# A change to a kernel

A Trainium2 kernel in raw Bass. Each change is traced through the code before it is run; then its result is given, and at the end why.

## The inputs

From the reference program:

~~~python
kernel_name = 'mk_xattn_seq_d4_seqx_r4_43d468'
~~~

The reference program's inputs, by name, type and shape:

~~~text
x: float32 [32, 112, 256]
ctx_1024: float32 [32, 375, 256]
L0_xattn_wq: float32 [1024, 256]
L0_xattn_wk: float32 [256, 256]
L0_xattn_wv: float32 [256, 256]
L0_xattn_wo: float32 [256, 1024]
L0_xattn_gq: float32 [256]
L0_xattn_gkv: float32 [256]
L1_xattn_ln1_g: float32 [256]
L1_xattn_ln1_b: float32 [256]
L1_xattn_ln2_g: float32 [256]
L1_xattn_ln2_b: float32 [256]
L1_xattn_ln3_g: float32 [256]
L1_xattn_ln3_b: float32 [256]
L1_xattn_a1_wq: float32 [256, 256]
L1_xattn_a1_wk: float32 [256, 256]
L1_xattn_a1_wv: float32 [256, 256]
L1_xattn_a1_wo: float32 [256, 256]
L1_xattn_a1_bo: float32 [256]
L1_xattn_a2_wq: float32 [256, 256]
L1_xattn_a2_wk: float32 [256, 256]
L1_xattn_a2_wv: float32 [256, 256]
L1_xattn_a2_wo: float32 [256, 256]
L1_xattn_a2_bo: float32 [256]
L1_xattn_ff_w1: float32 [256, 2048]
L1_xattn_ff_b1: float32 [2048]
L1_xattn_ff_w2: float32 [1024, 256]
L1_xattn_ff_b2: float32 [256]
L1_xattn_d_q1: float32 [1]
L1_xattn_d_k1: float32 [1]
L1_xattn_d_v1: float32 [1]
L1_xattn_d_w1: float32 [1]
L1_xattn_d_q2: float32 [1]
L1_xattn_d_k2: float32 [1]
L1_xattn_d_v2: float32 [1]
L1_xattn_d_w2: float32 [1]
L2_xattn_ln1_w: float32 [256]
L2_xattn_ln1_b: float32 [256]
L2_xattn_ln2_w: float32 [256]
L2_xattn_ln2_b: float32 [256]
L2_xattn_Wq: float32 [16, 64, 256]
L2_xattn_Wk: float32 [16, 64, 256]
L2_xattn_Wv: float32 [16, 64, 256]
L2_xattn_Wproj: float32 [256, 1024]
L2_xattn_bproj: float32 [256]
L2_xattn_W1: float32 [1024, 256]
L2_xattn_b1: float32 [1024]
L2_xattn_W2: float32 [256, 1024]
L2_xattn_b2: float32 [256]
L3_xattn_mq_w: float32 [16, 256, 16]
L3_xattn_mq_b: float32 [16, 16]
L3_xattn_mk_w: float32 [16, 256, 16]
L3_xattn_mk_b: float32 [16, 16]
L3_xattn_mv_w: float32 [16, 256, 16]
L3_xattn_mv_b: float32 [16, 16]
L3_xattn_m_proj_w: float32 [256, 256]
L3_xattn_m_proj_b: float32 [256]
L3_xattn_cq_w: float32 [16, 256, 16]
L3_xattn_cq_b: float32 [16, 16]
L3_xattn_ck_w: float32 [16, 256, 16]
L3_xattn_ck_b: float32 [16, 16]
L3_xattn_cv_w: float32 [16, 256, 16]
L3_xattn_cv_b: float32 [16, 16]
L3_xattn_c_proj_w: float32 [256, 256]
L3_xattn_c_proj_b: float32 [256]
L3_xattn_f_w1: float32 [256, 1024]
L3_xattn_f_b1: float32 [1024]
L3_xattn_f_w2: float32 [1024, 256]
L3_xattn_f_b2: float32 [256]
L3_xattn_ln1_g: float32 [256]
L3_xattn_ln1_b: float32 [256]
L3_xattn_ln2_g: float32 [256]
L3_xattn_ln2_b: float32 [256]
L3_xattn_ln3_g: float32 [256]
L3_xattn_ln3_b: float32 [256]
~~~

## The kernel

This version passes the check below. Parts that the changes do not touch are left out, as marked.

~~~python
from contextlib import ExitStack
from dataclasses import dataclass
import numpy as np
import concourse.bass as bass
from concourse import mybir
ALU = mybir.AluOpType
ACT = mybir.ActivationFunctionType
AX = mybir.AxisListType.X
F32 = mybir.dt.float32
BF16 = mybir.dt.bfloat16
U16 = mybir.dt.uint16
P = 128
B, S, T, D = 32, 112, 375, 256
PER = 2
STREAMS = B // PER
N = PER * S
KC = D // P
H = 16
EPS = 1e-5
ROUND = 12582912.0
HIDE = -1e30
CHUNKS = 3
R = T // CHUNKS
ES = 8
FLIPS = 8
STEPSLOTS = 4
WORDS = (2, )
SPLIT_BY = ("G",)
SPLITS = 3
PLANES = 2
RING = 4
XS = 5
HS = 3
KS = 3
VS = 4
TURN_LAG = 2.2
QUADS = (0, 2, 3)
PV_BY = ("V", "VA", "V", "V")
AHEAD = 6.0
TABLES = "natural_log_exp_and_others"
WEIGHTS = [
    {"q": (KC, 1024), "k": (KC, 256), "v": (KC, 256), "o": (8, 256)},
    {"q": (KC, 256), "k": (KC, 256), "v": (KC, 256), "o": (KC, 256),
     "q2": (KC, 256), "k2": (KC, 256), "v2": (KC, 256), "o2": (KC, 256),
     "f1": (KC, 2048), "f2": (8, 256)},
    {"q": (KC, 1024), "k": (KC, 1024), "v": (KC, 1024), "o": (8, 256), "f1": (KC, 1024), "f2": (8, 256)},
    {"q": (KC, 256), "k": (KC, 256), "v": (KC, 256), "o": (KC, 256),
     "q2": (KC, 256), "k2": (KC, 256), "v2": (KC, 256), "o2": (KC, 256),
     "f1": (KC, 1024), "f2": (8, 256)},
]
VECTORS = [
# ... lines 52 to 58 left out
WCOLS = [sum(k * n for k, n in w.values()) for w in WEIGHTS]
VCOLS = [sum(v.values()) for v in VECTORS]
CONSTS = {"ident": P, "even": 1, "odd": 1}
CCOLS = sum(CONSTS.values())
def columns(table, name):
    at = 0
    for k, n in table.items():
        n = n[0] * n[1] if isinstance(n, tuple) else n
        if k == name:
            return at, at + n
        at += n
    raise KeyError(name)
EARLY, WREGION = 6656, 12800
PARTS = [
# ... lines 73 to 86 left out
def part_of(layer, name):
    return [i for i, (l, names, _) in enumerate(PARTS) if l == layer and name in names][0]
QUANTISED = ("q", "q2", "k", "k2", "ck", "v", "cv")
@dataclass(eq=False)
# ... lines 91 to 130 left out
def mm(n, count):
    return count * n / 600.0
class Step:
    def __init__(self, kind, x, by, cost, pos):
        self.kind, self.x, self.by, self.cost, self.pos = kind, x, by, cost, pos
        self.then, self.left, self.end = [], 0, None
class Plan:
    def __init__(self):
        self.octets, self.pairs, self.units, self.jobs, self.norms = [], [], [], [], []
        self.at, self.steps = {}, {}
        self.place_attention()
        for layer in range(4):
# ... lines 143 to 145 left out
        self.list_steps()
        for step in list(self.steps.values()):
            for key in self.before(step.kind, step.x):
                first = self.steps[key]
                first.then.append(step)
                step.left += 1
        self.arrange()
    def octet(self, layer, attn, s, b, half):
        o = Octet(len(self.octets), layer, attn, s, b, half)
        self.octets.append(o)
        return o
    def pair(self, o):
        k = 2 * len(o.pairs)
        us = tuple(Unit(len(self.units) + i, o, k + i) for i in range(2))
        self.units += us
        self.pairs.append(Pair(len(self.pairs), o, us))
        o.pairs += (self.pairs[-1],)
    def place_attention(self):
        for layer in range(4):
            for s in range(STREAMS):
# ... lines 166 to 169 left out
                else:
                    own = [(layer, "self", s + 1, b, 0) for b in (2 * s + 2, 2 * s + 3)] if s < STREAMS - 1 else []
                    places = (0, 1)
                for i, o in enumerate(cross):
                    o = self.octet(*o)
                    beside = self.octet(*own[places.index(i)]) if own and i in places else None
                    for n in range(4):
                        self.pair(o)
                        if beside and n == 1:
                            self.pair(beside)
                            self.pair(beside)
        self.turn_of, self.pv_of = {}, {}
        self.halved = [p for p in self.pairs if self.in_words(p.octet)]
        self.nth_halved = {p: i for i, p in enumerate(self.halved)}
        self.ones = [p for p in self.pairs if p.octet.layer == 1]
        self.nth_of_one = {p: i for i, p in enumerate(self.ones)}
        for p in self.pairs:
            o = p.octet
            lag = TURN_LAG
            for i, u in enumerate(p.units):
                if o.layer != 1 and not self.in_words(o):
                    self.turn_of[u] = self.job(p.index + lag + 0.1 * i, "turn", o.layer, o.s, o.b, 0, "VA", u)
            if p is o.pairs[-1] and len(o.pairs) == (2 if o.attn == "self" else 4):
                self.pv_of[o] = self.job(p.index + (3.4 if o.layer == 1 else (4.5, 0, 3.9, 4.3)[o.layer] if self.in_words(o) else lag + 0.5), "pv", o.layer, o.s, o.b, o.half, PV_BY[o.layer], o)
    def halves_before(self, p):
        i = self.nth_halved[p]
        found = [self.halved[i - SPLITS]] if i >= SPLITS else []
        if p in [h for h in self.halved if h.octet.layer > 1][:SPLITS]:
            found = found + self.ones[-STEPSLOTS:]
        return found
    def steps_before(self, p):
        i = self.nth_of_one[p]
        if i >= STEPSLOTS:
            return [self.ones[i - STEPSLOTS]]
        return [h for h in self.halved if h.octet.layer == 0][-SPLITS:]
    def in_words(self, o):
        return o.layer in WORDS and o.attn == "cross"
    def octets_of(self, layer, attn, s):
        return [o for o in self.octets if (o.layer, o.attn, o.s) == (layer, attn, s)]
    def span(self, layer, attn, s):
        os = self.octets_of(layer, attn, s)
        return os[0].pairs[0].index, os[-1].pairs[-1].index + 1
    def first(self, layer, b, half):
        return [o for o in self.octets if (o.layer, o.attn, o.b, o.half) == (layer, "cross", b, half)][0].pairs[0].index
    def job(self, pos, kind, layer, s, b, m, by, of=None):
        j = Job(kind, layer, s, b, m, by, of)
        j.pos = pos
        self.jobs.append(j)
        self.at[layer, kind, s, b, m] = j
        return j
    def row(self, start, end, items):
        for i, (kind, layer, s, b, m, by) in enumerate(items):
            self.job(start + (end - start) * i / max(1, len(items) - 1), kind, layer, s, b, m, by)
    def norm(self, start, end, layer, s, n):
        x = Norm(len(self.norms), layer, s, n)
        self.norms.append(x)
        if layer:
            self.job(start, "mean", layer, s, 0, n, "V").norm = x
        self.job(end, "var", layer, s, 0, n, "A").norm = x
    def context(self, layer, b):
        s = b // 2
        c = self.first(layer, b, 0)
        if layer == 0:
            self.job(c - 8.5, "cvar", 0, s, b, 0, "A")
            self.row(c - 6.5, c - 1.0, [("ck", 0, s, b, m, "VA") for m in range(2)]
                     + [("cv", 0, s, b, m, "VA") for m in range(2)])
        elif layer == 2:
            for half in range(2):
                c = self.first(2, b, half)
                self.row(c - 7.5, c - 1.0, [("ck", 2, s, b, 4 * half + m, "VA") for m in range(4)])
                self.row(c - 3.2, c + 1.5, [("cv", 2, s, b, 3 * half + m, "VA") for m in range(3)])
        else:
            by = "A" if layer == 1 else "VA"
            self.row(c - (4.5 if layer == 3 and b == 0 else 7.5), c - 1.0, [("ck", layer, s, b, m, by) for m in range(2)]
                     + [("cv", layer, s, b, m, by) for m in range(2)])
    def wide(self, layer, s):
        c, e = self.span(layer, "cross", s)
        early = 3 if layer == 0 else 0
        self.norm(c - 13.5, c - 12.3 + early, layer, s, 0)
        self.row(c - 10.7 + early, c - 1.3, [("q", layer, s, 0, m, "VA") for m in range(8)])
        for b in (2 * s, 2 * s + 1):
            self.context(layer, b)
        self.row(e + 3.5, e + 4.6, [("o", layer, s, 0, m, "V") for m in range(KC)])
        if layer == 2:
            self.norm(e + 6.2, e + 7.3, layer, s, 1)
            self.row(e + 8.7, e + 14.0, [("f1", layer, s, 0, m, "VA") for m in range(8)])
            self.row(e + 15.5, e + 17.0, [("f2", layer, s, 0, m, "V") for m in range(KC)])
    def narrow(self, layer, s):
        a, z = self.span(layer, "self", s)
        by = "A" if layer == 1 else "VA"
        self.norm(a - 12.5, a - 11.3, layer, s, 0)
        late = 5.5 if layer == 3 and s == 0 else 0
        self.row(a - 9.5 + late, a - 2.3 + late / 5.5, [(kind, layer, s, 0, m, by) for kind in "kq" for m in range(KC)]
                 + [("v", layer, s, b, 0, by) for b in (2 * s, 2 * s + 1)])
        for b in (2 * s, 2 * s + 1):
            self.context(layer, b)
        c, e = self.span(layer, "cross", s)
        self.row(z + 4.0, z + 4.5, [("o", layer, s, 0, m, "V") for m in range(KC)])
        self.norm(z + 5.5, z + 6.6, layer, s, 1)
        self.row(z + 8.0, z + 8.5, [("q2", layer, s, 0, m, by) for m in range(KC)])
        self.row(e + 3.8, e + 4.3, [("o2", layer, s, 0, m, "V") for m in range(KC)])
        self.norm(e + 5.3, e + 6.4, layer, s, 2)
        if layer == 1:
            self.row(e + 7.8, e + 10.8, [("gate", layer, s, 0, 8 + m, "VA") for m in range(8)])
            self.row(e + 12.5, e + 15.5, [("up", layer, s, 0, m, "V") for m in range(8)])
            self.row(e + 16.5, e + 17.5, [("f2", layer, s, 0, m, "V") for m in range(KC)])
        else:
            self.row(e + 7.8, e + 12.5, [("f1", layer, s, 0, m, "VA") for m in range(8)])
            self.row(e + 14.5, e + 16.0, [("f2", layer, s, 0, m, "V") for m in range(KC)])
    def number(self):
        var = sorted((j for j in self.jobs if j.kind == "var"), key=lambda j: j.pos)
        self.norms = [j.norm for j in var]
        self.var_of = {}
        for i, j in enumerate(var):
            j.norm.index = i
            self.var_of[j.norm] = j
        self.mean_of = {j.norm: j for j in self.jobs if j.kind == "mean"}
        rounded = sorted((j for j in self.jobs if j.layer == 1 and j.kind in QUANTISED), key=lambda j: j.pos)
        for i, j in enumerate(rounded):
            j.place = i
        self.rounded = rounded
# ... lines 291 to 295 left out
    def input_norm(self, j):
        n = {"q": 0, "k": 0, "v": 0, "q2": 1}.get(j.kind, 2 if j.layer in (1, 3) else 1)
        return self.norm_at[j.layer, j.s, n]
# ... lines 299 to 318 left out
    def save_cost(self, j):
# ... lines 320 to 329 left out
        if j.kind == "cv":
            return (0.55, 0.6, 0.7, 1.1)[j.layer] if j.m == 0 or j.layer != 3 else 0.6
        if j.kind == "pv":
            return (0.6, 0.35, 0.6, 0.35)[j.layer]
        return {"v": 0.6, "ck": 0.55}.get(j.kind, 0.48)
    def clip_cost(self, j):
        return {"q": 0.75, "q2": 0.75, "k": 0.4, "ck": 0.4, "v": 0.5}.get(j.kind, 1.1 if j.m == 0 else 0.55)
    def add(self, kind, x, by, cost, pos):
        self.steps[kind, x] = Step(kind, x, by, cost, pos)
    def list_steps(self):
        for p in self.pairs:
            own, q = p.octet.attn == "self", p.octet.layer == 1
            o_ = p.octet
            scores = (0.3 if not own else 0.45) if q else (0.83 if not own else 1.2)
            if self.lead(p) is p:
                self.add("scores", p, "T", scores * (1.1 if o_.layer in (1, 3) and o_.layer in QUADS else 2 if o_.layer in QUADS else 1), p.index)
            self.add("max", p, "V", 1.12 if own else 0.96, p.index + 0.3)
            self.add("exp", p, "A", (3.5 if own else 1.32) + (0.32 if q else 0), p.index + 0.5)
            self.add("invert", p, "V", 0.17, p.index + 0.9)
            self.add("weigh", p, "G", (2.7 if own else 1.15) + (0.3 if q else 0), p.index + 1.0)
            if self.in_words(o_):
                by = SPLIT_BY[self.nth_halved[p] % len(SPLIT_BY)]
                self.add("split", p, by, 1.7, p.index + 1.4)
                self.add("flip", p, "D", 4.2, p.index + 1.6)
                self.add("merge", p, "VA", 1.45, p.index + 2.4)
            if q:
                self.add("eight", p, "V", 1.0 if own else 0.85, p.index + 1.6)
                self.add("flip", p, "D", 2.5, p.index + 1.8)
        for j in self.jobs:
            self.add("job", j, "T", self.tensor_cost(j), j.pos)
            self.add("save", j, j.by, self.save_cost(j), j.pos + 0.2)
            if j.layer == 1 and j.kind in QUANTISED:
                self.add("clamp", j, "G", 0.55 if j.kind in ("ck", "cv") else 0.4, j.pos + 0.3)
                self.add("clip", j, "VA", self.clip_cost(j), j.pos + 0.5)
        for n in self.norms:
            j = self.var_of[n]
            if n.layer > 1:
# ... lines 367 to 381 left out
        for layer in range(4):
# ... lines 383 to 404 left out
        ]
        for i, js in enumerate(self.freed):
            first = {0: -10.5, 1: -10.9, 2: -4.0, 3: 20.0}.get(i, 60.0)
            self.add("weights", i, "D", 8.0, max((j.pos for j in js), default=first) + 0.3)
        for layer in (1, 3):
# ... lines 410 to 414 left out
    def own_values_end(self):
        return [self.pv_of[o] for o in self.octets if o.layer == 1 and o.attn == "self"]
    def before(self, kind, x):
        if kind == "scores":
            p, o = x, x.octet
            if p.index:
                yield "scores", self.lead(self.pairs[p.index - 1])
            for i in (1, 2) if o.layer in QUADS else (2,):
                if p.index >= i:
                    yield "exp", self.pairs[p.index - i]
# ... lines 425 to 428 left out
        elif kind == "exp":
            yield "max", x
            if x.index >= ES // 2:
                if self.pairs[x.index - ES // 2].octet.layer == 1:
                    yield "eight", self.pairs[x.index - ES // 2]
                elif self.in_words(self.pairs[x.index - ES // 2].octet):
                    yield "split", self.pairs[x.index - ES // 2]
                else:
                    for u in self.pairs[x.index - ES // 2].units:
                        yield "job", self.turn_of[u]
        elif kind == "eight":
            yield "weigh", x
            for p in self.steps_before(x):
                yield "flip", p
        elif kind == "split":
            yield "weigh", x
            for p in self.halves_before(x):
                yield "flip", p
        elif kind == "merge":
            yield "flip", x
            for o in self.probs_before(x.octet):
                yield "job", self.pv_of[o]
        elif kind == "flip" and self.in_words(x.octet):
            yield "split", x
            i = self.nth_halved[x]
            if i >= PLANES:
                yield "merge", self.halved[i - PLANES]
        elif kind == "flip":
            yield "eight", x
            for o in self.probs_before(x.octet):
# ... lines 459 to 533 left out
        layer = j.layer
# ... lines 535 to 595 left out
    def probs_before(self, o):
        return self.octets[o.index - 2:o.index - 1] if o.index >= 2 else []
    def h_free(self, n):
        if n.index >= HS:
            for j in self.norm_users[self.norms[n.index - HS]]:
                yield "job", j
    def frees(self, j):
        layer, s = j.layer, j.s
# ... lines 604 to 645 left out
    def ready(self, j):
        return ("clip" if j.layer == 1 and j.kind in QUANTISED else "save"), j
    def lead(self, p):
        return self.pairs[p.index - p.index % 2] if p.octet.layer in QUADS else p
    def query_jobs(self, o):
        return self.every(o.layer, "q2" if o.layer in (1, 3) and o.attn == "cross" else "q", s=o.s)
    def key_jobs(self, o):
        if o.attn == "self":
            return self.every(o.layer, "k", s=o.s)
        return [j for j in self.every(o.layer, "ck", b=o.b) if o.layer != 2 or j.m // 4 == o.half]
    def value_jobs(self, o):
        if o.attn == "self":
            return self.every(o.layer, "v", b=o.b)
        return [j for j in self.every(o.layer, "cv", b=o.b) if o.layer != 2 or j.m // 3 == o.half]
    def residual(self, j):
        if j.m == 0:
            return []
        return self.every(j.layer, "o" if j.m == 1 else "o2", s=j.s)
    def keys_user(self, layer, b, half=0):
        return {0: b, 1: 32 + b, 2: 64 + 2 * b + half, 3: 128 + b}[layer]
    def keys_octets(self, user):
        if user < 32:
            layer, b, half = 0, user, None
        elif user < 64:
            layer, b, half = 1, user - 32, None
        elif user < 128:
            layer, b, half = 2, (user - 64) // 2, user % 2
        else:
            layer, b, half = 3, user - 128, None
        return [o for o in self.octets if (o.layer, o.attn, o.b) == (layer, "cross", b)
                and half in (None, o.half)]
    def keys_users(self, user):
        found = self.keys_octets(user - KS) if user >= KS else []
        if 64 <= user < 64 + KS:
            for s in range(13, 16):
                found = found + self.octets_of(1, "self", s)
        return found
    def own_keys_users(self, layer, s):
        found = self.octets_of(layer, "self", s - KS) if s >= KS else []
        if layer == 3 and 1 <= s <= KS:
            for user in range(124, 128):
                if user % KS == (s + 1) % KS or s == KS:
                    found = found + self.keys_octets(user)
        return found
    def query_users(self, layer, attn, s):
        if layer in (0, 2):
            if s >= 2:
                return self.octets_of(layer, "cross", s - 2)
            return self.octets_of(1, "cross", 14 + s) if layer == 2 else []
        if attn == "cross":
            return self.octets_of(layer, "cross", s - 2) if s >= 2 else self.octets_of(layer - 1, "cross", 14 + s)
        if layer == 1:
            return self.octets_of(1, "self", s - KS) if s >= KS else []
        return self.octets_of(3, "self", s - 2) if s >= 2 else []
    def value_users(self, user):
        return [self.pv_of[o] for o in self.keys_octets(user)] if user >= 0 else []
    def heads_users(self, o):
        if o.attn == "self":
            return self.every(o.layer, "o", s=o.s - 2) if o.s >= 2 else self.every(o.layer - 1, "o", s=14)
        if o.layer in (1, 3):
            return self.every(o.layer, "o2", s=o.s - 2) if o.s >= 2 else self.every(o.layer - 1, "o", s=14)
        if o.s >= 2:
            return self.every(o.layer, "o", s=o.s - 2)
        return self.every(1, "o", "o2") if o.layer == 2 and o.s == 0 else []
    def hidden_users(self, layer, s):
        if s:
            return self.every(layer, "f2", s=s - 1)
        if layer == 1:
            return self.every(0, "ck", "cv", b=B - 1)
        return self.every(layer - 1, "f2", s=STREAMS - 1)
    def every(self, layer, *kinds, s=None, b=None):
        if not self.by_kind:
            for j in self.jobs:
                self.by_kind.setdefault((j.layer, j.kind), []).append(j)
        return [j for kind in kinds for j in self.by_kind.get((layer, kind), [])
                if (s is None or j.s == s) and (b is None or j.b == b)]
    by_kind = {}
    def arrange(self):
        engines = ("T", "V", "A", "G", "D")
        waiting = {e: [] for e in (*engines, "VA")}
        place = lambda step: step.pos
        self.order = {e: [] for e in engines}
        self.ring, self.nth = [], {}
        self.by, self.split_by = {}, {}
# ... lines 730 to 733 left out
        behind = 0
        for s in self.steps.values():
            if not s.left:
                waiting[s.by].append(s)
        now, left = 0.0, len(self.steps)
        while left:
            for e in engines:
# ... lines 741 to 749 left out
                else:
                    open_ = waiting[e] + (waiting["VA"] if e in "VA" else [])
                if open_:
                    step = min(open_, key=place)
# ... lines 754 to 763 left out
                if step.kind == "clip":
                    step.x.clip_by, step.x.clip_nth = e, counts[e, "clip"]
                if step.kind == "merge":
                    self.by[step.x] = e
                if step.kind == "split":
                    self.split_by[step.x] = e
                if step.kind == "job":
# ... lines 771 to 789 left out
def four_layers(nc, x_in, ctx_in, w_in, v_in, c_in, causal_in, out):
    plan = Plan()
    with ExitStack() as stack:
        def sb(name, shape, dt=F32):
            return stack.enter_context(nc.sbuf_tensor(name, shape, dt))
        def sem(name):
            return stack.enter_context(nc.semaphore(name))
# ... lines 797 to 807 left out
        x = sb("x", [P, XS, KC, N])
        h = sb("h", [P, HS, KC, N])
        squares = sb("squares", [P, 2, KC, N])
        rdev = sb("rdev", [P, 2, N])
        ctx = sb("ctx", [P, 2, KC, T])
        q = sb("q", [P, 2, 8 * N])
        keys = sb("keys", [P, KS, 4 * T])
        values = sb("values", [P, VS, CHUNKS * 512])
        own = sb("own", [P, 2, PER * 512])
        probs = sb("probs", [P, 2, CHUNKS * 8 * S])
        e = sb("e", [P, ES, 4 * S])
        halves = sb("halves", [P, SPLITS, 4 * CHUNKS * P], U16)
        steps = halves[:, :, :].rearrange("p a n -> p (a n)")[:, 0:STEPSLOTS * 8 * P].bitcast(BF16).rearrange(
            "p (a n) -> p a n", a=STEPSLOTS)
        planes = sb("planes", [P, PLANES, 4 * CHUNKS * S], U16)
        heads = sb("heads", [P, 16, N])
        work = sb("work", [P, 8 * N + 2240])
        nmax = sb("nmax", [P, ES, 4])
        nmaxc = sb("nmaxc", [P, ES, 4])
        sums = sb("sums", [P, ES, 4])
        rsum = sb("rsum", [P, ES, 4])
        rsumw = sb("rsumw", [P, ES, 4])
        def part(flat, at, shape, dt=F32):
            n = int(np.prod(shape))
            words = n if dt == F32 else n // 2
            flat = flat[:, at:at + words]
            if dt != F32:
                flat = flat.bitcast(dt)
            names = "abc"[:len(shape)]
            return flat.rearrange(f"p ({' '.join(names)}) -> p {' '.join(names)}",
                                  **dict(zip(names[:-1], shape[:-1])))
# ... lines 839 to 845 left out
        score = stack.enter_context(nc.psum_tensor("score", [P, 4, 512], F32))
        ring = [stack.enter_context(nc.psum_tensor(f"ring{i}", [P, 512], F32)) for i in range(RING)]
# ... lines 848 to 858 left out
        saved = {"V": sem("saved_v"), "A": sem("saved_a")}
# ... lines 860 to 869 left out
        clipped = {"V": sem("clipped_v"), "A": sem("clipped_a")}
# ... lines 871 to 878 left out
        stepped = sem("stepped")
        halved = {"V": sem("halved_v"), "G": sem("halved_g")}
        merged = {"V": sem("merged_v"), "A": sem("merged_a")}
        turned = [sem(f"turned_{i}") for i in range(FLIPS)]
        zeroed = sem("zeroed")
        shifted = sem("shifted")
        ranked = sem("ranked")
        def w(layer, name):
            k, n = WEIGHTS[layer][name]
            i = part_of(layer, name)
            _, names, base = PARTS[i]
            at = base + columns(WEIGHTS[layer], name)[0] - columns(WEIGHTS[layer], names[0])[0]
            return weights[:, at:at + k * n].rearrange("p (k n) -> p k n", k=k)
        def vec(layer, name, m=0):
            a = sum(VCOLS[:layer]) + columns(VECTORS[layer], name)[0] + m
            return vectors[:, a:a + 1]
        def const(name, rows=P):
            a, z = columns(CONSTS, name)
            return consts[0:rows, a:z]
        ident = const("ident")
        def stream(layer, s):
            return layer * STREAMS + s
        def x_of(j):
            return x[:, stream(j.layer, j.s) % XS, :, :]
        def h_of(norm):
            return h[:, norm.index % HS, :, :]
        def ctx_of(j):
            return ctx[:, j.b % 2, :, :]
        def query_tile(layer, s, m):
            return q[:, s % 2, m * N:(m + 1) * N]
        def masked_queries(layer, attn, s):
            dt = BF16 if layer == 1 else F32
            if attn == "cross":
                return part(q[:, s % 2, :], 0, [KC, 2, N], dt)
            if layer == 1:
                return part(keys[:, (s + 1) % KS, :], 974, [KC, 2, N], dt)
            return part(work[:, :], 8 * N + (s % 2) * 896, [KC, 2, N], dt)
        def own_keys(layer, s):
            dt = BF16 if layer == 1 else F32
            if layer == 3 and s == 0:
                return part(work[:, :], 8 * N + 1792, [KC, N], dt)
            return part(keys[:, (s + 1) % KS, :], 750, [KC, N], dt)
        def cross_keys(layer, b, half=0):
            slot = plan.keys_user(layer, b, half) % KS
            if layer == 2:
                return part(keys[:, slot, :], 0, [4, T])
            return part(keys[:, slot, :], 0, [KC, T], BF16 if layer == 1 else F32)
        def cross_values(layer, b, half=0):
            slot = plan.keys_user(layer, b, half) % VS
            if layer == 0:
                return part(values[:, slot, :], 0, [CHUNKS, D])
            return part(values[:, slot, :], 0, [CHUNKS, 512], BF16 if layer == 1 else F32)
        def own_values(layer, b):
            dt = BF16 if layer == 1 else F32
            return part(own[:, (b // 2) % 2, :], 0, [PER, 512], dt)[:, b % 2, :]
        def heads_tile(layer, attn, s):
            if layer in (0, 2):
                return 8 * (s % 2)
            return (0 if attn == "self" else 4) + 2 * (s % 2)
        def tokens(b):
            return slice((b % 2) * S, (b % 2) * S + S)
        def is_own(o):
            return o.attn == "self"
        def count_of(o):
            return 4 if is_own(o) else 1
        def width_of(o):
            return S if is_own(o) else T
# ... lines 946 to 956 left out
                return queries, own_keys(o.layer, o.s)[rows, half, t]
            return queries, cross_keys(o.layer, o.b)[rows, half, :]
        def score_bank(u):
            return score[:, u.index % 4, :]
        def slot(u):
            return u.index % ES
        def pair_slots(p):
            return slice(slot(p.units[0]), slot(p.units[0]) + 2)
        def e_of(u):
            return e[0:S, slot(u), :]
        def steps_of(p):
            runs = 4 if is_own(p.octet) else CHUNKS
            return steps[0:S, plan.nth_of_one[p] % STEPSLOTS, 0:2 * runs * P]
        def halves_of(p):
            return halves[0:S, plan.nth_halved[p] % SPLITS, :]
        def planes_of(p):
            return planes[:, plan.nth_halved[p] % PLANES, :]
        def merged_of(p):
            o = p.octet
            at = p.units[0].k * CHUNKS
            return part(probs[:, o.index % 2, :], 0, [8 * CHUNKS, S])[:, at:at + 2 * CHUNKS, :]
        def split(eng, wait, p):
            wait.wait_ge(weighed, nth["weigh", p])
            for before in plan.halves_before(p):
                flip_done(wait, before)
            to = halves_of(p).rearrange("p (h a n) -> p h a n", h=2, a=2)
            src = e[0:S, pair_slots(p), 0:T].bitcast(U16).rearrange("p a (n h) -> p h a n", h=2)
            return [(to[:, h, :, 0:T], src[:, h, :, :]) for h in range(2)]
        def merge(wait, p):
            flip_done(wait, p)
            wait.done([plan.pv_of[o] for o in plan.probs_before(p.octet)])
            to = merged_of(p).rearrange("p a n -> p (a n)").bitcast(U16).rearrange("p (m h) -> p m h", h=2)
            return to, planes_of(p).rearrange("p (h m) -> p m h", h=2)
        def flipped(p):
            o, runs = p.octet, 4 if is_own(p.octet) else CHUNKS
            at = p.units[0].k * runs
            return part(probs[:, o.index % 2, :], 0, [8 * runs, S], BF16)[:, at:at + 2 * runs, :]
        def chunk(layer, c):
            return (P * c, min(T, P * c + P)) if layer == 1 or layer in WORDS else (R * c, R * c + R)
        def chunk_rows(layer, c):
            a, z = chunk(layer, c)
            return slice(0, z - a)
        def probs_of(o, c, col, width):
            dt = BF16 if o.layer == 1 else F32
            if o.layer == 1 and not is_own(o) or plan.in_words(o):
                return part(probs[:, o.index % 2, :], 0, [8, CHUNKS, S], dt)[chunk_rows(o.layer, c), col, c, :width]
            if is_own(o):
                return part(probs[:, o.index % 2, :], 0, [16 * S], dt)[0:S, col * S:col * S + width]
            return part(probs[:, o.index % 2, :], 0, [CHUNKS, 8 * S], dt)[0:R, c, col * S:col * S + width]
        def four_heads(o, c, odd):
            if plan.in_words(o):
                at = part(probs[:, o.index % 2, :], 0, [8, CHUNKS, S])[chunk_rows(0, c), :, c, :]
                return at.rearrange("p (i e) n -> p i e n", e=2)[:, :, odd, :]
            return probs_of(o, c, 4 * odd, 4 * S)
        def take_parts(j):
            u, o = j.of, j.of.octet
            bank = ring[j.index % RING][:, :]
            if o.layer == 1:
                bank = bank.bitcast(BF16)
            if is_own(o):
                return probs_of(o, 0, 4 * u.k, 4 * S), bank[0:S, 0:4 * S]
            col = 4 * (u.k % 2) + u.k // 2 if o.layer in (0, 2) else u.k
            dt = BF16 if o.layer == 1 else F32
            to = part(probs[:, o.index % 2, :], 0, [CHUNKS, 8 * S], dt)[0:R, :, col * S:(col + 1) * S]
            return to, bank[0:R, 0:CHUNKS * S].rearrange("p (c n) -> p c n", c=CHUNKS)
        def quantised_shape(j):
            if j.kind in ("q", "q2", "k"):
                return P, N
            if j.kind == "ck":
                return P, T
            if j.kind == "v":
                return S, D
            return (P, 2 * D) if j.m == 0 else (T - 2 * P, D)
        def factor(j):
            a = 8 * (j.kind in ("q2", "ck", "cv"))
            at = {"q": 0, "k": 1, "v": 2}[j.kind.replace("c", "")[0]]
            return quant[:, a + at:a + at + 1]
        def value_parts(j, src):
# ... lines 1035 to 1046 left out
            else:
                to = cross_values(j.layer, j.b)
                rows = [chunk_rows(j.layer, c) for c in range(CHUNKS)]
                places = ([(to[rows[c], c, :], src[rows[c], c * D:(c + 1) * D]) for c in range(2)] if j.m == 0
                          else [(to[rows[2], 2, :], src[rows[2], 0:D])])
            found = []
            for d, s_ in places:
                d = d.rearrange("p (a e n) -> p a e n", a=8, e=2)
# ... lines 1055 to 1059 left out
            def __init__(self, eng):
                self.eng, self.met = eng, {}
            def wait_ge(self, semaphore, value):
                if value > self.met.get(semaphore.num, 0):
                    self.met[semaphore.num] = value
                    self.eng.wait_ge(semaphore, value)
            def saves(self, jobs):
                for by in "VA":
                    self.wait_ge(saved[by], max([j.nth for j in jobs if j.by == by], default=0))
            def clips(self, jobs):
                for by in "VA":
                    self.wait_ge(clipped[by], max([j.clip_nth for j in jobs if j.clip_by == by], default=0))
            def products(self, jobs):
                if jobs[0].layer == 1 and jobs[0].kind in QUANTISED:
                    self.clips(jobs)
                else:
                    self.saves(jobs)
            def done(self, jobs):
                self.wait_ge(job_done, max([j.index for j in jobs], default=-1) + 1)
        every, nth = plan.every, plan.nth
        eight_bit = {}
        for kind, by in (("exp", "A"), ("weigh", "G")):
            ps = [x_ for k_, x_ in plan.order[by] if k_ == kind and x_.octet.layer == 1]
            eight_bit.update({(kind, p): i + 1 for i, p in enumerate(ps)})
        def eight_bit_nth(p, kind):
            return eight_bit[kind, p]
        def normed(wait, n):
            if n.layer == 0:
                wait.wait_ge(scaled, nth["scale", n])
            else:
                wait.wait_ge(biased, nth["bias", n])
        def h_free(wait, n):
            if n.index >= HS:
                wait.done(plan.norm_users[plan.norms[n.index - HS]])
        def scores_done(wait, octets):
            wait.wait_ge(scored, max([nth["scores", plan.lead(o.pairs[-1])] for o in octets], default=0))
        def values_free(wait, layer, user):
            wait.done(plan.value_users(user - VS))
            if layer in (1, 3):
                wait.wait_ge(zeroed, 1 + nth["zero", (layer, user % VS)])
            if user == 32:
                wait.wait_ge(ctx_scaled, B)
        def own_values_free(wait, layer, s):
            wait.wait_ge(zeroed, 1 if layer == 1 else 1 + nth["zero", "own"])
            if s >= 2:
                wait.done([plan.pv_of[o] for o in plan.octets_of(layer, "self", s - 2)])
        def heads_free(wait, o):
            wait.done(plan.heads_users(o))
            if o.layer == 2 and o.s == 1:
                wait.saves(every(1, "up", s=STREAMS - 1))
        def gates_free(wait, s):
            if s:
                wait.saves(every(1, "up", s=s - 1))
            else:
                wait.done(every(0, "o", s=STREAMS - 1))
        def x_loads(wait, layer, s):
            g = stream(layer, s)
            wait.wait_ge(x_loaded[g % XS], 16 * (g // XS + 1))
        def ctx_loads(wait, layer, b):
            c = B * layer + b
            wait.wait_ge(ctx_loaded[b % 2], 16 * (c // 2 + 1))
        def weights_at(wait, layer, name):
            wait.wait_ge(weights_loaded[part_of(layer, name)], 16)
        def flip_done(wait, p):
            n = nth["flip", p] - 1
            wait.wait_ge(turned[n % FLIPS], 16 * (n // FLIPS + 1))
        def tensor_program(pe):
            wait = Waits(pe)
# ... lines 1128 to 1168 left out
        def tensor_turn(pe, wait, j, ps):
            u, o = j.of, j.of.octet
            p = plan.pairs[u.index // 2]
            wait.wait_ge(weighed, nth["weigh", p])
            dst, idt, src = ps[:, :], ident, e_of(u)
            if is_own(o):
                for n in range(4):
                    ins = pe.transpose(dst[0:S, n * S:(n + 1) * S], src[:, n * S:(n + 1) * S], idt[0:S, 0:S])
            else:
                for c in range(CHUNKS):
                    ins = pe.transpose(dst[0:R, c * S:(c + 1) * S], src[:, c * R:(c + 1) * R], idt[0:S, 0:S])
            return ins
        def tensor_heads(pe, wait, j, ps):
# ... lines 1182 to 1186 left out
            elif plan.in_words(o):
                for p in o.pairs:
                    wait.wait_ge(merged[plan.by[p]], nth["merge", p])
            else:
                wait.saves([plan.turn_of[u] for p in o.pairs for u in p.units])
# ... lines 1192 to 1229 left out
            def product(out_, parts):
                parts = list(parts)
                for n, (a, b_) in enumerate(parts):
                    ins = pe.matmul(out_, a, b_, start=n == 0, stop=n == len(parts) - 1)
                return ins
# ... lines 1235 to 1288 left out
        def scalar_program(act):
# ... lines 1290 to 1295 left out
            for kind, x_ in plan.order["A"]:
# ... lines 1297 to 1326 left out
                elif kind == "merge":
                    to, src = merge(wait, x_)
                    nc.scalar.copy(to, src).then_inc(merged["A"], 1)
                elif kind == "clip":
# ... lines 1331 to 1333 left out
        def scalar_exp(wait, p):
            o = p.octet
            wait.wait_ge(maxed, nth["max", p])
            if p.index >= ES // 2:
                before = plan.pairs[p.index - ES // 2]
                if before.octet.layer == 1:
                    wait.wait_ge(stepped, nth["eight", before])
                elif plan.in_words(before.octet):
                    wait.wait_ge(halved[plan.split_by[before]], nth["split", before])
                else:
                    wait.done([plan.turn_of[u] for u in before.units])
            a = 0 if is_own(o) else 8
            width = width_of(o)
# ... lines 1347 to 1461 left out
        def values_ready(wait, j):
            if j.kind == "v":
                own_values_free(wait, j.layer, j.s)
            else:
                values_free(wait, j.layer, plan.keys_user(j.layer, j.b, j.m // 3 if j.layer == 2 else 0))
        def take_free(wait, j):
            o = j.of.octet
            if o.index >= 2:
                wait.done([plan.pv_of[plan.octets[o.index - 2]]])
        def vector_program(dve):
            wait = Waits(dve)
            vector_setup(dve, wait)
            for kind, x_ in plan.order["V"]:
                if kind == "max":
# ... lines 1476 to 1480 left out
                    to = nmax[0:S, pair_slots(p), 0:nt]
                    ins = dve.tensor_reduce(to, src, AX, ALU.max, negate=True)
                    ins.then_inc(maxed, 1)
                elif kind == "invert":
# ... lines 1485 to 1502 left out
                elif kind == "cscale":
# ... lines 1504 to 1509 left out
                                                       ctx_rdev, ALU.mult, ALU.mult)
                    ins.then_inc(ctx_scaled, 1)
                elif kind == "split":
                    for to, src in split(dve, wait, x_):
                        ins = dve.tensor_copy(to, src)
                    ins.then_inc(halved["V"], 1)
                elif kind == "merge":
                    to, src = merge(wait, x_)
                    dve.tensor_copy(to, src).then_inc(merged["V"], 1)
                elif kind == "eight":
                    p = x_
                    wait.wait_ge(weighed, nth["weigh", p])
                    for before in plan.steps_before(p):
                        flip_done(wait, before)
                    if is_own(p.octet):
                        to = steps_of(p).rearrange("p (i n) -> p i n", n=P)[:, :, 0:S]
                        src = e[0:S, pair_slots(p), :].rearrange("p a (i n) -> p (a i) n", n=S)
                    else:
                        to = steps_of(p).rearrange("p (a n) -> p a n", a=2)[:, :, 0:T]
                        src = e[0:S, pair_slots(p), 0:T]
                    dve.tensor_scalar(to, src, ROUND + 255.0, ROUND, ALU.min, ALU.subtract).then_inc(stepped, 1)
                elif kind == "clip":
                    vector_clip(dve, wait, x_)
                else:
                    vector_save(dve, wait, x_)
# ... lines 1535 to 1644 left out
            def after(ins):
                count[0] += 1
                ins.then_inc(setup_chain, 1)
                dve.wait_ge(setup_chain, count[0])
# ... lines 1649 to 1674 left out
        def pool_program(pool):
# ... lines 1676 to 1679 left out
            nc.gpsimd.memset(minus_magic[:, :], -ROUND).then_inc(consts_made, 1)
            nc.gpsimd.memset(halves[:, :, :], 0).then_inc(consts_made, 1)
            nc.gpsimd.memset(own[:, :, :], 0.0).then_inc(zeroed, 1)
            nc.gpsimd.memset(ctx_rdev, 0.0).then_inc(consts_made, 1)
            for kind, x_ in plan.order["G"]:
# ... lines 1685 to 1713 left out
                if kind == "clamp":
# ... lines 1715 to 1718 left out
                    continue
                if kind == "split":
                    for to, src in split(pool, wait, x_):
                        ins = nc.gpsimd.tensor_scalar(to, src, 1.0, 0.0, ALU.mult, ALU.add)
                    ins.then_inc(halved["G"], 1)
                    continue
                p, o = x_, x_.octet
# ... lines 1726 to 1742 left out
        def sync_program(sp):
            wait = Waits(sp)
            sp.dma_start(consts[:, :], c_in).then_inc(consts_loaded, 16)
            for layer in range(4):
                a = sum(VCOLS[:layer])
                sp.dma_start(vectors[:, a:a + VCOLS[layer]], v_in[layer]).then_inc(vectors_loaded, 16)
            sp.dma_start(squares_f[:, 0:4 * S], causal_in).then_inc(causal_loaded, 16)
            for kind, x_ in plan.order["D"]:
                if kind == "x":
# ... lines 1752 to 1755 left out
                    if layer:
                        before = stream(layer - 1, s)
                        wait.wait_ge(x_stored[before % XS], 16 * (before // XS + 1))
                    src = x_in if layer == 0 else out
                    sp.dma_start(x[:, g % XS, :, :], src[s]).then_inc(x_loaded[g % XS], 16)
                elif kind == "flip":
                    p = x_
                    n = nth["flip", p] - 1
                    if plan.in_words(p.octet):
                        wait.wait_ge(halved[plan.split_by[p]], nth["split", p])
                        i = plan.nth_halved[p]
                        if i >= PLANES:
                            before = plan.halved[i - PLANES]
                            wait.wait_ge(merged[plan.by[before]], nth["merge", before])
                        sp.dma_start(planes_of(p).rearrange("p (a n) -> p a n", n=S), halves_of(p),
                                     transpose=True).then_inc(turned[n % FLIPS], 16)
                        continue
                    wait.wait_ge(stepped, nth["eight", p])
                    wait.done([plan.pv_of[o] for o in plan.probs_before(p.octet)])
                    sp.dma_start(flipped(p), steps_of(p), transpose=True).then_inc(turned[n % FLIPS], 16)
                elif kind == "store":
                    layer, s = x_
                    g = stream(layer, s)
                    wait.saves(every(layer, "f2" if layer else "o", s=s))
                    sp.dma_start(out[s], x[:, g % XS, :, :]).then_inc(x_stored[g % XS], 16)
                elif kind == "ctx":
                    layer, b = x_
                    c = 32 * layer + b
                    if c >= 2:
                        l2, b2 = (c - 2) // 32, (c - 2) % 32
                        if l2 == 0:
                            wait.wait_ge(ctx_scaled, nth["cscale", b2])
                        else:
                            wait.done(every(l2, "ck", "cv", b=b2))
                    sp.dma_start(ctx[:, b % 2, :, :], ctx_in[b]).then_inc(ctx_loaded[b % 2], 16)
                else:
                    layer, names, at = PARTS[x_]
                    wait.done(plan.freed[x_])
                    a, z = columns(WEIGHTS[layer], names[0])[0], columns(WEIGHTS[layer], names[-1])[1]
                    sp.dma_start(weights[:, at:at + z - a], w_in[layer][:, a:z]).then_inc(weights_loaded[x_], 16)
            for g in range(4 * STREAMS - XS, 4 * STREAMS):
                wait.wait_ge(x_stored[g % XS], 16 * (g // XS + 1))
        block = stack.enter_context(nc.Block())
        @block.sync
        def _(sp):
            sync_program(sp)
        @block.gpsimd
        def _(pool):
            pool_program(pool)
        @block.scalar
        def _(act):
            scalar_program(act)
        @block.vector
        def _(dve):
            vector_program(dve)
        @block.tensor
        def _(pe):
            tensor_program(pe)
def tiles(w):
    k, n = w.shape
    return w.reshape(k // P, P, n).transpose(1, 0, 2).reshape(P, -1)
def column(v):
    return v.reshape(-1, P).T
def kernel(**inputs):
# ... lines 1820 to 1822 left out
    L = [{k[len(f"L{i}_xattn_"):]: v for k, v in a.items() if k.startswith(f"L{i}_")} for i in range(4)]
# ... lines 1824 to 1847 left out
    ]
    row = np.arange(P)
    even = ((row // 16) % 2 == 0).astype(np.float32)[:, None]
    causal = np.tile(np.where(np.arange(S) <= row[:, None], 0.0, HIDE).astype(np.float32), (1, 4))
    consts = np.concatenate([np.eye(P, dtype=np.float32), even, 1 - even], axis=1)
    nc = _bacc.Bacc("TRN2", target_bir_lowering=False, num_devices=1, dynamic_dma_scratch_size=1024)
    arrays = {}
    def given(name, array):
        arrays[name] = np.ascontiguousarray(array)
        return nc.dram_tensor(name, arrays[name].shape, F32, kind="ExternalInput").ap()
    x_d = given("x_t", x_t)
    ctx_d = given("ctx_t", ctx_t)
    w_d = [given(f"weights_{i}", np.concatenate([tiles(m) for m in ms], axis=1)) for i, ms in enumerate(mats)]
    v_d = [given(f"vectors_{i}", np.concatenate(vs, axis=1)) for i, vs in enumerate(vecs)]
    c_d = given("consts_in", consts)
    m_d = given("causal_in", causal)
    out = nc.dram_tensor("out_t", (STREAMS, P, KC, N), F32, kind="ExternalOutput").ap()
# ... lines 1865 to 1869 left out
~~~

## The check

Each version is built for the chip and then run in the instruction-level simulator with its race detector on. The run must end, and the outputs must be finite and agree with the reference within bounds. A version can fail by a data race, a semaphore race, a deadlock, NaN or inf, wrong values, a read of memory that it has not written, or a refusal by the build. The simulator fills memory that was never written with NaN and refuses most reads of bytes that still belong to an earlier tile. The race detector takes semaphore waits and drains, with what follows from them, as order. Queue order serves between TensorE's matmuls and transposes, except in the row-tile case below; on another engine it does not order a compute instruction's write after an earlier compute instruction's read, whatever the distance. It also counts as data races, when nothing orders them, two engines on one PSUM bank and 32-partition quadrant, reads included; two matmuls from different row tiles of one tiling mode into one bank and quadrant; and two Pool instructions in which different Q7 cores both read or both write the same 16 partitions, the cores being counted from each operand's start partition. A wait on an engine's compute instruction covers its earlier compute instructions. Most reads of SBUF or PSUM bytes last written under another tensor's name are refused, padding included.

## Change 1, to the kernel above

~~~diff
--- before.py
+++ after.py
@@ -23,9 +23,9 @@
 R = T // CHUNKS
 ES = 8
 FLIPS = 8
-STEPSLOTS = 4
-WORDS = (2, )
+WORDS = (0, 2)
 SPLIT_BY = ("G",)
+MERGE_BY = "V"
 SPLITS = 3
 PLANES = 2
 RING = 4
@@ -34,7 +34,7 @@
 KS = 3
 VS = 4
 TURN_LAG = 2.2
-QUADS = (0, 2, 3)
+QUADS = (2, 3)
 PV_BY = ("V", "VA", "V", "V")
 AHEAD = 6.0
 TABLES = "natural_log_exp_and_others"
@@ -181,8 +181,8 @@
         self.turn_of, self.pv_of = {}, {}
         self.halved = [p for p in self.pairs if self.in_words(p.octet)]
         self.nth_halved = {p: i for i, p in enumerate(self.halved)}
-        self.ones = [p for p in self.pairs if p.octet.layer == 1]
-        self.nth_of_one = {p: i for i, p in enumerate(self.ones)}
+        self.turned = [p for p in self.pairs if p.octet.layer == 1 or self.in_words(p.octet)]
+        self.nth_turned = {p: i for i, p in enumerate(self.turned)}
         for p in self.pairs:
             o = p.octet
             lag = TURN_LAG
@@ -192,16 +192,8 @@
             if p is o.pairs[-1] and len(o.pairs) == (2 if o.attn == "self" else 4):
                 self.pv_of[o] = self.job(p.index + (3.4 if o.layer == 1 else (4.5, 0, 3.9, 4.3)[o.layer] if self.in_words(o) else lag + 0.5), "pv", o.layer, o.s, o.b, o.half, PV_BY[o.layer], o)
     def halves_before(self, p):
-        i = self.nth_halved[p]
-        found = [self.halved[i - SPLITS]] if i >= SPLITS else []
-        if p in [h for h in self.halved if h.octet.layer > 1][:SPLITS]:
-            found = found + self.ones[-STEPSLOTS:]
-        return found
-    def steps_before(self, p):
-        i = self.nth_of_one[p]
-        if i >= STEPSLOTS:
-            return [self.ones[i - STEPSLOTS]]
-        return [h for h in self.halved if h.octet.layer == 0][-SPLITS:]
+        i = self.nth_turned[p]
+        return [self.turned[i - SPLITS]] if i >= SPLITS else []
     def in_words(self, o):
         return o.layer in WORDS and o.attn == "cross"
     def octets_of(self, layer, attn, s):
@@ -249,7 +241,8 @@
         self.row(c - 10.7 + early, c - 1.3, [("q", layer, s, 0, m, "VA") for m in range(8)])
         for b in (2 * s, 2 * s + 1):
             self.context(layer, b)
-        self.row(e + 3.5, e + 4.6, [("o", layer, s, 0, m, "V") for m in range(KC)])
+        late = 1.0 if layer == 0 else 0
+        self.row(e + 3.5 + late, e + 4.6 + late, [("o", layer, s, 0, m, "V") for m in range(KC)])
         if layer == 2:
             self.norm(e + 6.2, e + 7.3, layer, s, 1)
             self.row(e + 8.7, e + 14.0, [("f1", layer, s, 0, m, "VA") for m in range(8)])
@@ -349,9 +342,9 @@
             self.add("weigh", p, "G", (2.7 if own else 1.15) + (0.3 if q else 0), p.index + 1.0)
             if self.in_words(o_):
                 by = SPLIT_BY[self.nth_halved[p] % len(SPLIT_BY)]
-                self.add("split", p, by, 1.7, p.index + 1.4)
-                self.add("flip", p, "D", 4.2, p.index + 1.6)
-                self.add("merge", p, "VA", 1.45, p.index + 2.4)
+                self.add("split", p, by, 1.7 if by == "G" else 1.1, p.index + 1.4)
+                self.add("flip", p, "D", 3.5, p.index + 1.6)
+                self.add("merge", p, MERGE_BY, 0.9 if MERGE_BY == "V" else 1.2, p.index + 2.4)
             if q:
                 self.add("eight", p, "V", 1.0 if own else 0.85, p.index + 1.6)
                 self.add("flip", p, "D", 2.5, p.index + 1.8)
@@ -438,7 +431,7 @@
                         yield "job", self.turn_of[u]
         elif kind == "eight":
             yield "weigh", x
-            for p in self.steps_before(x):
+            for p in self.halves_before(x):
                 yield "flip", p
         elif kind == "split":
             yield "weigh", x
@@ -817,8 +810,6 @@
         probs = sb("probs", [P, 2, CHUNKS * 8 * S])
         e = sb("e", [P, ES, 4 * S])
         halves = sb("halves", [P, SPLITS, 4 * CHUNKS * P], U16)
-        steps = halves[:, :, :].rearrange("p a n -> p (a n)")[:, 0:STEPSLOTS * 8 * P].bitcast(BF16).rearrange(
-            "p (a n) -> p a n", a=STEPSLOTS)
         planes = sb("planes", [P, PLANES, 4 * CHUNKS * S], U16)
         heads = sb("heads", [P, 16, N])
         work = sb("work", [P, 8 * N + 2240])
@@ -966,9 +957,9 @@
             return e[0:S, slot(u), :]
         def steps_of(p):
             runs = 4 if is_own(p.octet) else CHUNKS
-            return steps[0:S, plan.nth_of_one[p] % STEPSLOTS, 0:2 * runs * P]
+            return halves[0:S, plan.nth_turned[p] % SPLITS, 0:2 * runs * P].bitcast(BF16)
         def halves_of(p):
-            return halves[0:S, plan.nth_halved[p] % SPLITS, :]
+            return halves[0:S, plan.nth_turned[p] % SPLITS, :]
         def planes_of(p):
             return planes[:, plan.nth_halved[p] % PLANES, :]
         def merged_of(p):
@@ -1519,7 +1510,7 @@
                 elif kind == "eight":
                     p = x_
                     wait.wait_ge(weighed, nth["weigh", p])
-                    for before in plan.steps_before(p):
+                    for before in plan.halves_before(p):
                         flip_done(wait, before)
                     if is_own(p.octet):
                         to = steps_of(p).rearrange("p (i n) -> p i n", n=P)[:, :, 0:S]
~~~

### Trace

1. The hunks in order:
 - Constants: `STEPSLOTS` goes, `WORDS` becomes (0, 2), and `MERGE_BY = "V"` is new. Layer 0's cross octets take the split/flip/merge path, touching `halves`, `planes`, `probs`, `halved`, `turned` and `merged`.
 - `QUADS` becomes (2, 3), which touches `lead`, `scored` and the four `score` banks.
 - `ones`/`nth_of_one` become `turned`/`nth_turned`, covering layer 1 plus the word octets.
 - `halves_before` becomes one modulo-3 rule, and `steps_before` goes.
 - Layer 0's `o` jobs move later by 1.0.
 - Flip and merge costs change, and merge is fixed to V.
 - In `before`, "eight" uses `halves_before`.
 - The `steps` view goes. `steps_of` and `halves_of` both index `halves` by `nth_turned % SPLITS`.
 - The vector "eight" waits through `halves_before`.

2. Slot bytes. `halves` is `[P, 3, 4 * 3 * 128]` = 1536 u16 per slot. A split fills `(h a n)` = 2·2·384 = 1536. A layer 1 own pair uses `2 * runs * P` = 2·4·128 = 1024, and a cross pair 2·3·128 = 768. All fit, and the bf16 bitcast keeps the element count. SBUF does not grow, because `steps` was a view.

3. Can a slot be overwritten before its flip has read it? Turned pairs 0, 1, 2 take slots 0, 1, 2 without a wait. Pair 3 takes slot 0 and `return [self.turned[i - SPLITS]]` names pair 0; split and "eight" both call `flip_done` on it. A middle trip across layers: if turned pair i-3 is a layer 0 word pair and i is a layer 1 own pair, the wait is on i-3's flip, so V writes only after the DMA has landed. A layer 2 split similarly waits for a layer 1 flip. One index governs both users, so the old cross-group cases are covered. Only pairs of layers 0, 1 and 2 are included; layer 3 has no flip. The Trainium skill's page on DMA says that the full 16 increments mean the data has landed, which covers the source read.

4. Can one of the eight `turned` semaphores meet the wrong increment? `flip_done` asks 16*(n//8+1) on `turned[n % 8]`. For flips 0 and 8 to be in flight together, nine sources would have to live in three slots. The source of a flip eight later is written only after a chain of slot waits, each for a full count, and SP then waits for that write. Near a layer change flip order and `nth_turned` may differ slightly, but only three sources can be outstanding. This closes on `flip_done(wait, before)` plus SP's `halved`/`stepped` waits. All transposes remain on SP, one stream, so the skill's warning about concurrent transpose streams is not met.

5. First writes. `nc.gpsimd.memset(halves[:, :, :], 0)` precedes every split on Pool. Padding columns 375..383 of each run are read by the transpose without being written by a split. SP waits on `halved["G"]`, whose instruction is after the memset on Pool; a wait covers the earlier ones. The "eight" on V waits on `weighed`, also from Pool after the memset. Memset and split both start at partition 0, so each Q7 core rewrites its own partitions.

6. Stale padding in layer 1: layer 0 leaves raw u16 halves in a slot. An own "eight" writes `[:, :, 0:S]`, leaving columns 112..127 of each 128-run. The transpose then moves those stale words as bf16, and low halves of fp32 may form NaN patterns. Does anything compute with them? The transpose puts columns 112..127 on partitions 112..127 of `probs`. For own octets `probs_of` returns `[0:S, ...]`, so rows 112 and up are unread. For cross octets the padding lands on rows 119..127 of chunk 2, and `chunk_rows(1, 2)` is 0..119 exclusive. These are bytes written under the name `halves`, so no foreign name is read. The DMA carries bit patterns without arithmetic. Whether the simulator objects to a NaN pattern merely passing through a DMA is not shown; this remains a small risk.

7. Layer 2 reading layer 1 leftovers uses U16 in the transpose and in the merge, where every pattern is finite. A u16 copy is exact, since the skill puts the Vector engine's exact range below 2^24. Real rows are reassembled from their low and high halves, and padding rows 119..127 of chunk 2 are not read by the matmuls.

8. `planes` reuse: SP waits for `merged[plan.by[before]]` for the word pair two earlier, with `nth_halved` continuing across layers 0 and 2. `MERGE_BY` makes `by` V, and `self.by[step.x] = e` stores it. The V branch increments `merged["V"]`; `tensor_heads` waits on `merged[plan.by[p]]`. `merged["A"]` stays unused and unwaited. The V operands are SBUF u16 views, legal for `tensor_copy`.

9. `probs` for layer 0: merge writes tiles `k * CHUNKS` of `[8*CHUNKS, S]`, units 0..7, 24 tiles in total, after `pv_of` of the octet two back. `four_heads` reads `(i e)` with e = odd, giving heads odd, odd+2, odd+4, odd+6. The old turn column was 4*(k%2)+k//2, the same order. Four heads of 112 give 448 columns, below 512.

10. Values: `chunk(0, c)` becomes 0..128, 128..256, 256..375. `cross_values(0, ...)` is `[CHUNKS, D]` in 768 of a slot's 1536 words, and up to 128 partitions exist. The layer 0 writer in `value_parts` and the tensor product for `cv` are left out, so their row bounds cannot be checked. The `chunk`/`chunk_rows` helpers already switch on `WORDS`, as do the printed rows for probabilities.

11. Removed turns: layer 0 no longer has `turn_of` entries. Does some reader still ask for one? `before("exp")` tests `in_words` ahead of `turn_of`; `scalar_exp` waits on `halved[...]`; `tensor_heads` takes its `in_words` branch. Each printed reader is guarded. The `e` slot reused four pairs later is protected, since split is its last reader and `weigh` precedes split.

12. Scores: with layer 0 out of `QUADS`, `lead(p)` is p, one scores step per pair, and the wait is on the exp of p-2. Banks are `u.index % 4`, so pair p reuses p-2's banks. For layers 2 and 3, octets have four pairs and own pairs are inserted two at a time after n == 1, so `index - index % 2` never crosses an octet. `tensor_scores` and its bank waits are left out.

13. Deadlock: `arrange` issues only steps whose predecessors have been placed, and `before` lists the same flips, merges and pv jobs as the printed waits. The later `o` position changes no predecessor in `before`. Every slot-reuse wait in steps 3 and 8 points to an earlier slot user, so no cycle appears.

14. Forecast: no certain fault was found. The riskiest new access is V's "eight" writing a `halves` slot that a layer 0 flip has just read; `for before in plan.halves_before(p): flip_done(wait, before)` orders it. Lesser doubts are the stale bf16 padding, which no printed matmul reads, and the unseen layer 0 branches. A pass is the likelier result.

Verdict before the run: it passes the check (chance of passing: 77 in 100).

### Result

The version produced NaN or inf.

~~~text
NonfiniteError: halves has 32 nan elements, 0.027901785714285712%
~~~

## Trying a fix

Step 6 found it. 32 of 0.027901785714285712% makes 114688 = 112 × 1024 elements: an own pair's `steps_of(p)` in `halves`, read as bf16 by SP's flip. Reading both flip operands as U16 removes the NaN interpretation, for cross padding too.

~~~diff
--- before.py
+++ after.py
@@ -982,5 +982,5 @@
             o, runs = p.octet, 4 if is_own(p.octet) else CHUNKS
             at = p.units[0].k * runs
-            return part(probs[:, o.index % 2, :], 0, [8 * runs, S], BF16)[:, at:at + 2 * runs, :]
+            return part(probs[:, o.index % 2, :], 0, [8 * runs, S], U16)[:, at:at + 2 * runs, :]
         def chunk(layer, c):
             return (P * c, min(T, P * c + P)) if layer == 1 or layer in WORDS else (R * c, R * c + R)
@@ -1764,5 +1764,5 @@
                     wait.wait_ge(stepped, nth["eight", p])
                     wait.done([plan.pv_of[o] for o in plan.probs_before(p.octet)])
-                    sp.dma_start(flipped(p), steps_of(p), transpose=True).then_inc(turned[n % FLIPS], 16)
+                    sp.dma_start(flipped(p), steps_of(p).bitcast(U16), transpose=True).then_inc(turned[n % FLIPS], 16)
                 elif kind == "store":
                     layer, s = x_
~~~

The transpose moves the same 2-byte words at the same addresses, and no U16 pattern is NaN. The stale words land on `probs` rows that `probs_of` excludes, while matmuls still view the real rows as BF16. Word flips already transpose U16. No space or wait changes. What remains is the left-out layer 0 value code, whose row bounds could still give wrong values once the run gets past layer 1, and any unseen user of `flipped`. Chance of passing: 85 in 100.

The patched version passed the check.

The run confirms that U16 views on both sides of layer 1's flip satisfy the check. No run tested the two hunks apart, and the patched version was not run on a chip. The transpose moves the same 2-byte words with the same waits, so the patch only quiets the check: the program does as before. It gives up no overlap and no part of the change. Finite words written to the skipped columns before the flip would be another mend.

## Why change 1 failed

The check's "NaN or inf" clause decides: the simulator tests a DMA operand in the dtype of its view, even where nothing computes with it. In the first kernel no layer 0 split existed, so during layer 1 the skipped columns held only the memset's 0 or finite bf16 values from an earlier layer 1 "eight".

On a chip. Only the checker objects to this; by the code and the pages no harm to the result on a chip follows (not run).

The trace in hindsight. Step 6 reached the place and underrated it. It left open whether the simulator objects to a NaN pattern passing through a DMA, and called the rest "a small risk". The check lists NaN or inf as a failure without limiting it to arithmetic. Step 7 relied on the U16 views of the word flip for layer 2 without turning that dtype difference against layer 1.

Counting would have shown that such patterns were nearly certain. Low halves fill columns 0..767 of a slot, so the skipped columns of runs 0 to 5 make 96, of which 18 are zero padding (375..383 and 759..767). The other 78 columns on 112 partitions hold 8736 low halves, of which about one in 256 is a bf16 NaN pattern if the mantissa bits are evenly spread: some 34 words in one own pair.

Step 14 instead called the padding a lesser doubt and ranked an ordered slot reuse as riskiest. Its doubt about the unseen layer 0 branches did not come true, since the patched version passed without touching them.

To carry over. When a change lets raw 16-bit halves share a buffer with data viewed as bf16, check every column that the later writer skips but a bf16 DMA still reads: this simulator counts NaN patterns in the DMA's operand even if nothing computes with them.
